# A change to a kernel

A Trainium2 kernel in raw Bass. Each change is traced through the code before it is run; then its result is given, and at the end why.

## The inputs

From the reference program:

~~~python
kernel_name = 'mk_seq_postln_d1_jaxref_r4_5cb9ad'
_drawn_inputs = setup_inputs
def setup_inputs(seed: int=0):
    np.random.seed(seed)
    _w = jnp.asarray
    def _L0_attn_setup():
        import jax, jax.numpy as jnp
        import numpy as np
        B, S, E, H = (2, 512, 256, 16)
        D = E // H
        key = jax.random.key(seed)
        ks = jax.random.split(key, 8)
        hidden_states = jax.random.normal(ks[0], (B, S, E), dtype=jnp.float32)
        Wq = jax.random.normal(ks[1], (E, E), dtype=jnp.float32) * 0.02
        Wk = jax.random.normal(ks[2], (E, E), dtype=jnp.float32) * 0.02
        Wv = jax.random.normal(ks[3], (E, E), dtype=jnp.float32) * 0.02
        bq = jnp.zeros((E,), jnp.float32)
        bk = jnp.zeros((E,), jnp.float32)
        bv = jnp.zeros((E,), jnp.float32)
        eye = jnp.eye(E, dtype=jnp.float32)
        Wfq = eye + jax.random.normal(ks[4], (E, E), dtype=jnp.float32) * 0.02
        Wfk = eye + jax.random.normal(ks[5], (E, E), dtype=jnp.float32) * 0.02
        bfq = jnp.zeros((E,), jnp.float32)
        bfk = jnp.zeros((E,), jnp.float32)
        return dict(hidden_states=hidden_states, Wq=Wq, bq=bq, Wk=Wk, bk=bk, Wv=Wv, bv=bv, Wfq=Wfq, bfq=bfq, Wfk=Wfk, bfk=bfk)
    _L0_attn_in = _L0_attn_setup()
    def _L0_ffn_setup():
        import jax, jax.numpy as jnp
        import numpy as np
        B, S, D, T = (4, 1024, 256, 8)
        key = jax.random.key(seed)
        k1, k2, k3, k4 = jax.random.split(key, 4)
        x = jax.random.normal(k1, (B, S, D), dtype=jnp.float32)
        tile_sigs = jax.random.normal(k2, (T, D), dtype=jnp.float32)
        bound = 1.0 / np.sqrt(D)
        W = jax.random.uniform(k3, (T, D, D), minval=-bound, maxval=bound, dtype=jnp.float32)
        b = jax.random.uniform(k4, (T, D), minval=-bound, maxval=bound, dtype=jnp.float32)
        return {'x': x, 'tile_sigs': tile_sigs, 'W': W, 'b': b}
    _L0_ffn_in = _L0_ffn_setup()
    _d = {'L0_attn_hidden_states': _L0_attn_in['hidden_states'], 'L0_attn_Wq': _L0_attn_in['Wq'], 'L0_attn_bq': _L0_attn_in['bq'], 'L0_attn_Wk': _L0_attn_in['Wk'], 'L0_attn_bk': _L0_attn_in['bk'], 'L0_attn_Wv': _L0_attn_in['Wv'], 'L0_attn_bv': _L0_attn_in['bv'], 'L0_attn_Wfq': _L0_attn_in['Wfq'], 'L0_attn_bfq': _L0_attn_in['bfq'], 'L0_attn_Wfk': _L0_attn_in['Wfk'], 'L0_attn_bfk': _L0_attn_in['bfk'], 'L0_ffn_tile_sigs': _L0_ffn_in['tile_sigs'], 'L0_ffn_W': _L0_ffn_in['W'], 'L0_ffn_b': _L0_ffn_in['b']}
    _x0 = _d['L0_attn_hidden_states']
    _d['L0_attn_hidden_states'] = jax.random.normal(jax.random.fold_in(jax.random.key(seed), 1), (4, 1024, 256), dtype=_x0.dtype)
    del _x0
    return _d
def setup_inputs(seed=0):
    import zlib
    import numpy as np
    out = dict(_drawn_inputs(seed))
    spreads = {'L0_attn_bq': (0.0, 0.8),
     'L0_attn_bk': (0.0, 0.723),
     'L0_attn_bv': (0.0, 0.1),
     'L0_attn_bfq': (0.0, 0.414),
     'L0_attn_bfk': (0.0, 0.8)}
    factors = {'L0_attn_Wq': 3.13, 'L0_attn_Wfq': 3.15}
    for name, (base, spread) in spreads.items():
        noise = np.random.default_rng([zlib.crc32(name.encode()), seed]).standard_normal(out[name].shape)
        drawn = base * np.exp(spread * noise) if base else spread * noise
        out[name] = jnp.asarray(drawn.astype(out[name].dtype))
    for name, factor in factors.items():
        out[name] = (out[name] * factor).astype(out[name].dtype)
    return out
~~~

## The kernel

This version passes the check below. Parts that the changes do not touch are left out, as marked.

~~~python
from contextlib import ExitStack
import concourse.bass as bass
from concourse import mybir
F32 = mybir.dt.float32
F32R = mybir.dt.float32r
F16 = mybir.dt.float16
I32 = mybir.dt.int32
ALU = mybir.AluOpType
ACT = mybir.ActivationFunctionType
AX = mybir.AxisListType.X
P = 128
HEADS = 16
EPS = 1e-5
# ... lines 14 to 30 stand in the diff
def group_slot(g):
    return pair_slot((GROUP_FIRST[g] + GROUP_SIZES[g]) // 2 - 1)
CUTS = [16, 24, 28, 32]
ROW_TILES = [8, 8, 4, 19]
PHASE_FIRST = [sum(ROW_TILES[:k]) for k in range(len(CUTS))]
WORD = 8
WORD_FIRST = [sum(-(-c // WORD) for c in ROW_TILES[:k]) for k in range(len(CUTS) + 1)]
# ... lines 38 to 46 stand in the diff
    return range(n - n % GROUP, min(n - n % GROUP + GROUP, EXPERT_TILES))
def ends_group(n):
    return n == group_of(n)[-1]
def group_cols(n):
    return slice(group_of(n)[0], group_of(n)[-1] + 1)
NORM_SLOTS = []
for _n in range(EXPERT_TILES):
    _slot = c_slot(group_of(_n)[-1]) + 6 + (_n % GROUP) * (2 if _n < PACED - GROUP else 1)
    NORM_SLOTS.append(max([_slot] + [other + 1 for other in NORM_SLOTS[-1:]]))
def norm_slot(n):
    return NORM_SLOTS[n]
def at(slot_of, count, lag=0):
    out = {}
    for i in range(count):
        out.setdefault(slot_of(i) + lag, []).append(i)
    return out
def build(nc, x, xT, Wq, Wk, WfqT, WfkT, WvT, bq, bk, bv, bfq, bfk, sigsT, W, b, out):
    N, E = x.shape
    X = W.shape[0]
    BATCHES = 4
    assert NT == N // P == BATCHES * BATCH and E == 2 * P
    assert EXPERT_TILES == (N + X * (P - 1)) // P == sum(ROW_TILES)
    for cut, first, count in zip(CUTS[:-1], PHASE_FIRST, ROW_TILES):
# ... lines 70 to 73 left out
    ROW = E + 8
    REGION = N + P
    FILL = X * REGION
# ... lines 77 to 83 stand in the diff
            return ctx.enter_context(nc.sbuf_tensor(name, shape, dt))
        def sem(name):
            return ctx.enter_context(nc.semaphore(name))
        def sems(name, n):
            return [sem(f"{name}{i}") for i in range(n)]
        x_sb = sb("x_sb", [P, X_RING, E])
        xT_sb = sb("xT_sb", [P, 2, 2, CHUNK * P])
# ... lines 91 to 97 stand in the diff
        bv_row = sb("bv_row", [P, E])
        w_raw = sb("w_raw", [P, 4, 2, E])
        b_col = sb("b_col", [P, 2, 2])
# ... lines 101 to 104 left out
        before = sb("before", [P, P], F16)
# ... lines 106 to 112 left out
        iota_i = sb("iota_i", [P, 2 * X], I32)
        iota_j = sb("iota_j", [P, MOST], I32)
        j_f = sb("j_f", [P, MOST])
# ... lines 116 to 123 stand in the diff
        ekn = sb("ekn", [P, E_RING, E])
        esum = sb("esum", [P, 2, E])
        gT_sb = sb("gT_sb", [P, 2, E])
        ksum = sb("ksum", [P, 2])
# ... lines 128 to 134 stand in the diff
        stats = sb("stats", [P, NT, 6])
        mv = sb("mv", [P, NT, 2])
        lnv = sb("lnv", [P, NT])
        rstd = sb("rstd", [P, NT])
        nmr = sb("nmr", [P, NT])
        x1 = sb("x1", [P, NT, ROW])
# ... lines 141 to 146 left out
        row_of = sb("row_of", [P, NT], I32)
# ... lines 148 to 165 left out
        xs = sb("xs", [P, XS_RING, ROW])
        xs_id = sb("xs_id", [P, EXPERT_TILES], I32)
        xsT = sb("xsT", [P, 4, 2, P])
        yc = sb("yc", [P, Y_RING, E])
# ... lines 170 to 174 left out
        o_sb = sb("o_sb", [P, Y_RING, E])
        assert X ** WORD <= 1 << 24
        low = [ctx.enter_context(nc.psum_tensor(f"bank{i}", [P, 512], F32)) for i in range(3)]
        pair_banks = ctx.enter_context(nc.psum_tensor("pair_banks", [P, 2, 512], F32))
# ... lines 179 to 185 stand in the diff
        score_ps = bank[6][:, 0:GROUP_MOST * X].rearrange("p (t e) -> p t e", t=GROUP_MOST)
        rank_ps = bank[6][:, GROUP_MOST * X:2 * GROUP_MOST * X].rearrange("p (t e) -> p t e", t=GROUP_MOST)
        count_ps = bank[6][:, 2 * GROUP_MOST * X:2 * GROUP_MOST * X + X]
        gT_ps = bank[7][:, :].rearrange("p (c e) -> p c e", c=2)
        kv_ps = bank[7][:, 0:E].rearrange("p (h e) -> p h e", h=2)
        ksum_ps = bank[7][:, E:E + 2]
        def f_bank(n):
            return n % 2 if n < PHASE_FIRST[-1] else (0, 1, 3)[n % 3]
        def xsT_bank(n):
            return (2, 7)[n % 2] if n < PHASE_FIRST[-1] else (2, 7, 4)[n % 3]
        def last_in_bank(bank_of, n):
            same = [m for m in range(n) if bank_of(m) == bank_of(n)]
            return same[-1] if same else None
        def f_ps(n):
            return bank[f_bank(n)][:, 0:E]
        def xsT_ps(n):
            return bank[xsT_bank(n)][:, 0:E].rearrange("p (c t) -> p c t", c=2)
        wk_loaded, wq_loaded, wv_loaded = sem("wk_loaded"), sem("wq_loaded"), sem("wv_loaded")
# ... lines 204 to 206 left out
        b_widened, fold_ready, fold_high, fold_saved = sem("b_widened"), sem("fold_ready"), sem("fold_high"), sem("fold_saved")
        xT_loaded, x_loaded = sems("xT_loaded", 2), sems("x_loaded", X_RING // CHUNK)
        xTs_high, xTs_ready = sem("xTs_high"), sem("xTs_ready")
        proj_ready, neg_ready, exp_ready = sem("proj_ready"), sem("neg_ready"), sem("exp_ready")
# ... lines 211 to 213 left out
        eT_ready, eT_saved, ctx_ready = sem("eT_ready"), sem("eT_saved"), sem("ctx_ready")
# ... lines 215 to 221 left out
        rows_stored = sems("rows_stored", len(CUTS))
# ... lines 223 to 225 left out
        xs_loaded, xs_id_saved = sems("xs_loaded", XS_RING), sem("xs_id_saved")
# ... lines 227 to 229 left out
        out_stored = sems("out_stored", Y_RING)
# ... lines 231 to 235 left out
        def pair_of(p):
            return slice(2 * p, 2 * p + 2)
        def ring_pair(p, ring):
            return slice(2 * p % ring, 2 * p % ring + 2)
        def esums(t):
            return t // BATCH * (BATCH - 1) + max(t % BATCH, 1)
        def phase_of(cut_list, t):
            return min(k for k, cut in enumerate(cut_list) if t < cut)
        def expert_phase(n):
            return max(k for k, first_n in enumerate(PHASE_FIRST) if first_n <= n)
        def starts_word(n):
            return (n - PHASE_FIRST[expert_phase(n)]) % WORD == 0
        def load_experts(engine, n):
            k = expert_phase(n)
            engine.wait_ge(expert_tab_ready, k + 1)
            w = WORD_FIRST[k] + (n - PHASE_FIRST[k]) // WORD
            return engine.value_load(expert_tab[0:1, w:w + 1], min_val=0, max_val=X ** WORD - 1)
# ... lines 253 to 262 stand in the diff
        tiles_c, norms_c = at(c_slot, EXPERT_TILES), at(norm_slot, EXPERT_TILES)
# ... lines 264 to 270 stand in the diff
        def _(sp):
            def load_xT(c):
                if c >= 2:
                    sp.wait_ge(xTs_ready, CHUNK * (c - 1))
                sp.dma_start(xT_sb[:, c % 2, :, :], halves(xT[:, c * CHUNK * P:(c + 1) * CHUNK * P])
                             ).then_inc(xT_loaded[c % 2], 16)
            def load_x(c):
                ring = X_RING // CHUNK
# ... lines 279 to 286 left out
            sp.dma_start(w_raw[:, 2], halves(Wq)).then_inc(wq_loaded, 16)
            sp.dma_start(w_raw[:, 3], halves(WfqT)).then_inc(wq_loaded, 16)
# ... lines 289 to 294 left out
            for c in range(2, NT // CHUNK):
# ... lines 296 to 306 left out
            for k, (first_n, count) in enumerate(zip(PHASE_FIRST, ROW_TILES)):
                last = k == len(CUTS) - 1
                if last:
# ... lines 310 to 314 left out
                for n in range(first_n, first_n + count):
                    if n % GROUP == 0:
                        start = first_rows(n, GROUP)
                    if n == first_n:
                        sp.wait_ge(rows_stored[k], 16 * (CUTS[k] - (CUTS[k - 1] if k else 0)))
                        if last:
                            sp.wait_ge(pads_stored, 16 * X)
                            sp.wait_ge(fill_stored, 16)
                    if n >= XS_RING and n % GROUP == 0:
                        sp.wait_ge(xs_id_saved, n // GROUP - XS_RING // GROUP + 1)
                    sp.dma_start(xs[:, n % XS_RING, :], rows[bass.ds(start[n % GROUP], P), :]
                                 ).then_inc(xs_loaded[n % XS_RING], 16)
            for slot in range(Y_RING):
                sp.wait_ge(out_stored[slot], 16 * len(range(slot, EXPERT_TILES, Y_RING)))
        @block.gpsimd
        def _(pool):
# ... lines 331 to 357 left out
            pool.iota(x1[:, :, E].bitcast(I32), pattern=[[P, NT]], base=0, channel_multiplier=1).then_inc(consts_v, 1)
# ... lines 359 to 361 left out
            def expert_weights(c):
                pool.wait_ge(wx_loaded, 48)
                v = w_sb[:, c, :].rearrange("p (x e) -> p x e", x=X)[:, :, c * P:(c + 1) * P]
                pool.tensor_tensor(v, v, ident[:, None, :].to_broadcast([P, X, P]), ALU.add).then_inc(w_ready, 1)
            def sum_keys(t):
                b, k = divmod(t, BATCH)
                if k == 0:
                    return
                if k == 1:
                    if b >= 2:
                        pool.wait_ge(kv_ready, b - 1)
                    first_in = ekn[:, (t - 1) % E_RING, :]
# ... lines 374 to 377 left out
                pool.tensor_tensor(esum[:, b % 2, :], first_in, ekn[:, t % E_RING, :], ALU.add).then_inc(esum_ready, 1)
            def scatter_x1(t):
                g = max(g for g in range(len(GROUP_SIZES)) if GROUP_FIRST[g] <= t)
                pool.wait_ge(row_ready, g + 1)
                pool.wait_ge(x1_ready, t + 1)
                pool.indirect_dma_start(
                    out=rows, out_offset=bass.IndirectOffsetOnAxis(ap=row_of[:, t:t + 1], axis=0),
                    in_=x1[:, t, :], in_offset=None, bounds_check=last_row,
                    oob_is_err=False).then_inc(rows_stored[phase_of(CUTS, t)], 16)
            def scatter_out(n):
                pool.wait_ge(xs_id_saved, n // GROUP + 1)
                pool.wait_ge(f_normed, n + 1)
                pool.indirect_dma_start(
                    out=out, out_offset=bass.IndirectOffsetOnAxis(ap=xs_id[:, n:n + 1], axis=0),
# ... lines 392 to 401 stand in the diff
                    scatter_out(n)
        @block.scalar
        def _(act):
            act.dma_start(b_col[:, 0], bk).then_inc(wk_loaded, 16)
            act.dma_start(bf_row[:, 0], in_all(bfk)).then_inc(wk_loaded, 16)
            act.dma_start(b_col[:, 1], bq).then_inc(wq_loaded, 16)
            act.dma_start(bf_row[:, 1], in_all(bfq)).then_inc(wq_loaded, 16)
# ... lines 409 to 417 stand in the diff
                    act.wait_ge(g_done, t - E_RING + 1)
                    act.wait_ge(esum_ready, esums(t - E_RING))
                act.activation(ekn[:, t % E_RING, :], ek[:, t % 2, :], ACT.Copy,
                               scale=rz[:, t % 2:t % 2 + 1]).then_inc(ekn_ready, 1)
            def deviations(p):
                act.wait_ge(mv_ready, p + 1)
                act.activation(lnv[:, pair_of(p)], mv[:, pair_of(p), 1], ACT.Ln, bias=eps[:, 0:1]).then_inc(lnv_ready, 1)
                act.wait_ge(lnv_ready, p + 1)
                act.activation(rstd[:, pair_of(p)], lnv[:, pair_of(p)], ACT.Exp, scale=-0.5).then_inc(rstd_ready, 1)
            def save_x1T(p):
# ... lines 428 to 430 left out
                act.copy(x1T[:, p % 2], x1T_ps).then_inc(x1T_saved, 1)
            def save_gT(b):
                act.wait_ge(g_done, BATCH * (b + 1))
                if b:
                    act.wait_ge(kv_ready, b)
                act.copy(gT_sb[:, :, :], gT_ps).then_inc(gT_saved, 1)
            def normalise(t):
# ... lines 438 to 453 stand in the diff
                    act.wait_ge(f_ready, n - 3)
                act.copy(xsT[:, n % 4], xsT_ps(n)).then_inc(xsT_saved, 1)
                if ends_group(n):
                    first_n, last_n = group_of(n)[0], group_of(n)[-1]
                    act.copy(xs_id[:, group_cols(n)],
                             xs[:, first_n % XS_RING:last_n % XS_RING + 1, E].bitcast(I32)).then_inc(xs_id_saved, 1)
            def expert_deviations(n):
                cols = group_cols(n)
                act.wait_ge(f_mv, n // GROUP + 1)
                act.activation(c_lnv[:, cols], c_mv[:, cols, 1], ACT.Ln, bias=eps[:, 0:1]).then_inc(f_lnv, 1)
                act.wait_ge(f_lnv, n // GROUP + 1)
                act.activation(c_rstd[:, cols], c_lnv[:, cols], ACT.Exp, scale=-0.5).then_inc(f_rstd, 1)
            def normalise_expert(n):
                slot = n % Y_RING
                act.wait_ge(f_nmr, n // GROUP + 1)
                if n >= Y_RING:
                    act.wait_ge(out_stored[slot], 16 * (n // Y_RING))
                act.activation(o_sb[:, slot, :], yc[:, slot, :], ACT.Identity, scale=c_rstd[:, n:n + 1],
# ... lines 472 to 493 stand in the diff
                    if ends_group(n):
                        expert_deviations(n)
                for n in norms_c.get(S, ()):
                    normalise_expert(n)
        @block.vector
        def _(dve):
            def widen(i, loaded):
# ... lines 501 to 507 stand in the diff
                dve.wait_ge(fold_high, i + 1)
                dve.tensor_tensor(wc[:, 1], fold, wc[:, 0], ALU.subtract).then_inc(fold_saved, 1)
                dve.wait_ge(fold_ready, 2 * i + 2)
                dve.tensor_tensor(row[:, :], fold_row_ps, bf_row[:, i], ALU.add).then_inc(fold_saved, 1)
# ... lines 512 to 524 left out
            def split(t):
                part = xT_sb[:, t // CHUNK % 2, :, t % CHUNK * P:(t % CHUNK + 1) * P]
# ... lines 527 to 546 stand in the diff
            def key_values(b):
                dve.wait_ge(kv_ready, b + 1)
                if b >= 2:
                    dve.wait_ge(ctx_ready, BATCH * (b - 1))
# ... lines 551 to 554 left out
                for h in range(2):
                    dve.scalar_tensor_tensor(out=kv_tmp[:, h, :], in0=bv_row[:, h * P:(h + 1) * P],
                                             scalar=ksum[:, h:h + 1], in1=kv_ps[:, h, :],
                                             op0=ALU.mult, op1=ALU.add).then_inc(kv_biased, 1)
# ... lines 559 to 566 left out
            def denominators(p):
                dve.wait_ge(ctx_ready, 2 * p + 2)
                dve.reciprocal(rden[:, p % 2], ctx_pair[:, :, :, P:KVW]).then_inc(rden_ready, 1)
            def divide(p):
                dve.wait_ge(rden_ready, p + 1)
                dve.tensor_tensor(ctxn[:, p % 2].rearrange("p t (h w) -> p (t h) w", w=HW),
                                  ctx_pair[:, :, :, 0:P],
                                  rden[:, p % 2].rearrange("p t c h -> p (t c h)")[:, :, None]
                                  .to_broadcast([P, 2 * HEADS, HW]), ALU.mult).then_inc(ctxn_ready, 1)
            def add_tokens(p):
                dve.wait_ge(ctxn_ready, p + 1)
                if 2 * p >= Y_RING:
                    dve.wait_ge(x1_ready, 2 * p + 2 - Y_RING)
                dve.tensor_tensor(y[:, ring_pair(p, Y_RING), :], ctxn[:, p % 2], x_sb[:, ring_pair(p, X_RING), :],
                                  ALU.add).then_inc(y_ready, 1)
            def statistics(t):
                dve.wait_ge(y_ready, t // 2 + 1)
                dve.bn_stats(stats[:, t, :], y[:, t % Y_RING, :]).then_inc(stats_ready, 1)
            def moments(p):
                dve.wait_ge(stats_ready, 2 * p + 2)
                dve.bn_aggr(mv[:, 2 * p, :], stats[:, 2 * p, :])
                dve.bn_aggr(mv[:, 2 * p + 1, :], stats[:, 2 * p + 1, :]).then_inc(mv_ready, 1)
# ... lines 589 to 592 left out
            def route(g):
                size, hot = GROUP_SIZES[g], onehot[:, g % 2, 1:1 + GROUP_SIZES[g], :]
                dve.wait_ge(scored, (GROUP_FIRST[g] + size) // 2)
                dve.tensor_reduce(best[:, 0:size], score_ps[:, 0:size, :], AX, ALU.max).then_inc(best_ready, 1)
                yield
                dve.wait_ge(best_ready, g + 1)
                dve.tensor_tensor(is_best[:, 0:size, :], score_ps[:, 0:size, :],
                                  best[:, 0:size, None].to_broadcast([P, size, X]),
                                  ALU.is_equal).then_inc(is_best_ready, 1)
                yield
                dve.wait_ge(is_best_ready, g + 1)
                dve.tensor_tensor(is_best[:, 0:size, :], is_best[:, 0:size, :], falling[:, 0:size, :],
                                  ALU.mult).then_inc(ranked_best, 1)
                yield
                dve.wait_ge(ranked_best, g + 1)
                dve.tensor_reduce(first[:, 0:size], is_best[:, 0:size, :], AX, ALU.max).then_inc(first_ready, 1)
                yield
                dve.wait_ge(first_ready, g + 1)
                if g >= 2:
                    dve.wait_ge(rank_ready, g - 1)
                dve.tensor_tensor(hot, falling[:, 0:size, :], first[:, 0:size, None].to_broadcast([P, size, X]),
                                  ALU.is_equal).then_inc(onehot_ready, 1)
            def place(g):
# ... lines 616 to 618 left out
                with nc.allow_low_precision(reason="whole numbers below 2048 are exact"):
                    dve.tensor_reduce(onehot[:, 1 - g % 2, 0, :],
                                      onehot[:, g % 2, 0:1 + size, :].rearrange("p t x -> p x t"),
                                      AX, ALU.add).then_inc(carry_ready, 1)
                yield
                dve.wait_ge(at_row_ready, g + 1)
                with nc.allow_low_precision(reason="row numbers are whole"):
                    dve.tensor_reduce(row_of[:, GROUP_FIRST[g]:GROUP_FIRST[g] + size], at_row[:, 0:size, :],
                                      AX, ALU.add).then_inc(row_ready, 1)
# ... lines 628 to 633 left out
            def tables(k):
                J, first_n, last = ROW_TILES[k], PHASE_FIRST[k], k == len(CUTS) - 1
# ... lines 636 to 653 left out
                step(dve.tensor_tensor_scan(tile_end[:, :], ones_x[:, :], avail[:, :], 0.0, ALU.mult, ALU.add))
# ... lines 655 to 668 left out
                step(dve.tensor_reduce(off_f[:, 0:whole], skipped[:, 0:whole, :], AX, ALU.add))
                yield
                stepped()
                step(dve.scalar_tensor_tensor(out=off_f[:, 0:whole], in0=off_f[:, 0:whole], scalar=base[:, 0:1],
                                              in1=j_f[:, 0:whole], op0=ALU.add, op1=ALU.add))
# ... lines 674 to 677 left out
                step(dve.tensor_reduce(exp_f[:, 0:whole], past[:, 0:whole, :], AX, ALU.add))
# ... lines 679 to 687 left out
                step(dve.tensor_reduce(packed_f[:, 0:words], packed[:, 0:whole].rearrange("p (k i) -> p k i", i=WORD),
                                       AX, ALU.add))
# ... lines 690 to 693 left out
                if not last:
# ... lines 695 to 697 left out
                    step(dve.tensor_tensor(taken[:, :], taken[:, :], used[:, :], ALU.add))
# ... lines 699 to 703 left out
            def add_bias(n, word):
                dve.wait_ge(f_ready, n + 1)
                if n >= Y_RING:
                    dve.wait_ge(f_normed, n - Y_RING + 1)
                dve.tensor_tensor(yc[:, n % Y_RING, :], f_ps(n), bias_sb[:, expert_columns(word, n)],
                                  ALU.add).then_inc(f_biased, 1)
            def expert_shifts(n):
                cols = group_cols(n)
                dve.wait_ge(f_rstd, n // GROUP + 1)
                dve.scalar_tensor_tensor(out=c_nmr[:, cols], in0=c_mv[:, cols, 0], scalar=-1.0,
                                         in1=c_rstd[:, cols], op0=ALU.mult, op1=ALU.mult).then_inc(f_nmr, 1)
            def expert_statistics(n):
                dve.wait_ge(f_biased, n + 1)
                dve.bn_stats(c_stats[:, n, :], yc[:, n % Y_RING, :]).then_inc(f_stats, 1)
            def expert_moments(n):
                for i in group_of(n):
                    dve.wait_ge(f_stats, i + 1)
                    last = dve.bn_aggr(c_mv[:, i, :], c_stats[:, i, :])
                last.then_inc(f_mv, 1)
            dve.wait_ge(consts_v, 7)
# ... lines 724 to 779 stand in the diff
                    if starts_word(n):
                        word = load_experts(dve, n)
                    add_bias(n, word)
                for n in tiles_c.get(S - 4, ()):
# ... lines 784 to 786 left out
                for n in tiles_c.get(S - 5, ()):
# ... lines 788 to 790 left out
        def _(pe):
            def fold(i, loaded):
                pe.wait_ge(loaded, 64)
                for c in range(2):
                    for m in range(2):
                        last = pe.matmul(fold_ps[:, c * E:(c + 1) * E], w_raw[:, 2 * i, m, c * P:(c + 1) * P],
                                         w_raw[:, 2 * i + 1, m, :], start=(m == 0), stop=(m == 1))
                last.then_inc(fold_ready, 1)
                pe.wait_ge(b_widened, i + 1)
                for m in range(2):
                    last = pe.matmul(fold_row_ps, b_wide[:, i, m, :], w_raw[:, 2 * i + 1, m, :],
                                     start=(m == 0), stop=(m == 1))
                last.then_inc(fold_ready, 1)
            def keep_warm(count):
# ... lines 805 to 818 stand in the diff
                if t % CHUNK == 0:
                    ring = X_RING // CHUNK
# ... lines 821 to 825 left out
                for c in range(2):
                    last = pe.matmul(gT_ps[:, c, :], x_sb[:, t % X_RING, c * P:(c + 1) * P], ekn[:, t % E_RING, :],
                                     start=(k == 0 and c == 0), stop=(k == BATCH - 1), skip_group_check=True)
                last.then_inc(g_done, 1)
            def key_values(b):
# ... lines 831 to 837 left out
                pe.wait_ge(esum_ready, (b + 1) * (BATCH - 1))
                for h in range(2):
                    last = pe.matmul(ksum_ps[:, h:h + 1], esum[:, b % 2, h * P:(h + 1) * P], one_col[:, :],
# ... lines 841 to 847 stand in the diff
                    last = pe.transpose(eT_ps[:, c, :], eq[:, t % E_RING, c * P:(c + 1) * P], ident[:, :])
                last.then_inc(eT_ready, 1)
            def contexts(t):
                pe.wait_ge(eT_saved, t + 1)
                if t >= 2:
                    pe.wait_ge(ctxn_ready, t // 2)
# ... lines 854 to 860 stand in the diff
                pe.wait_ge(x1_ready, 2 * p + 2)
                if p:
                    pe.wait_ge(x1T_saved, p)
                for t in range(2):
                    for c in range(2):
                        last = pe.transpose(x1T_ps[:, t, c, :], x1[:, 2 * p + t, c * P:(c + 1) * P], ident[:, :])
                last.then_inc(x1T_ready, 1)
            def scores(p):
                g = max(g for g in range(len(GROUP_SIZES)) if GROUP_FIRST[g] <= 2 * p)
                pe.wait_ge(x1T_saved, p + 1)
                if p == 0:
# ... lines 872 to 878 stand in the diff
                    for c in range(2):
                        last = pe.matmul(score_ps[:, 2 * p + t - GROUP_FIRST[g], :], x1T[:, p % 2, t, c, :],
                                         sign[:, c, :], start=(c == 0), stop=(c == 1))
                last.then_inc(scored, 1)
# ... lines 883 to 896 left out
            def counts(k):
                g = CUT_GROUP[k]
                pe.wait_ge(carry_ready, g + 1)
                pe.wait_ge(at_row_ready, g + 1)
                pe.matmul(count_ps, ones[:, :], onehot[:, 1 - g % 2, 0, :], start=True, stop=True
                          ).then_inc(count_ready, 1)
            def expert_transposes(n):
                pe.wait_ge(xs_loaded[n % XS_RING], 16 * (n // XS_RING + 1))
# ... lines 905 to 907 left out
                elif xsT_bank(n) == 7:
                    pe.wait_ge(kv_biased, 2 * BATCHES)
                elif xsT_bank(n) == 2:
                    pe.wait_ge(eT_saved, NT)
                else:
                    pe.wait_ge(ctxn_ready, PAIRS)
                for c in range(2):
                    last = pe.transpose(xsT_ps(n)[:, c, :], xs[:, n % XS_RING, c * P:(c + 1) * P], ident[:, :])
                last.then_inc(xsT_ready, 1)
            def expert_products(n, word):
                pe.wait_ge(xsT_saved, n + 1)
                m = last_in_bank(f_bank, n)
# ... lines 920 to 926 stand in the diff
                    last = pe.matmul(f_ps(n), xsT[:, n % 4, c, :], w_sb[:, c, expert_columns(word, n)],
                                     start=(c == 0), stop=(c == 1))
                last.then_inc(f_ready, 1)
            pe.wait_ge(ones_ready, 1)
# ... lines 931 to 964 stand in the diff
                    expert_transposes(n)
                for n in tiles_c.get(S - 2, ()):
# ... lines 967 to 969 left out
def kernel(**inputs):
# ... lines 971 to 973 left out
    a = {k.split("_", 2)[2]: np.asarray(v) for k, v in inputs.items()}
    B, S, E = a["hidden_states"].shape
# ... lines 976 to 986 left out
    aps = {k: nc.dram_tensor(f"in_{k}", v.shape, mybir.dt.from_np(v.dtype), kind="ExternalInput").ap()
           for k, v in laid.items()}
    out = nc.dram_tensor("out", (B * S, E), F32, kind="ExternalOutput").ap()
# ... lines 990 to 992 left out
~~~

## The check

Each version is built for the chip and then run in the instruction-level simulator with its race detector on. The run must end, and the outputs must be finite and agree with the reference within bounds. A version can fail by a data race, a semaphore race, a deadlock, NaN or inf, wrong values, a read of memory that it has not written, or a refusal by the build. The simulator fills memory that was never written with NaN and refuses most reads of bytes that still belong to an earlier tile.

## Change 1, to the kernel above

~~~diff
--- before.py
+++ after.py
@@ -14,17 +14,34 @@
 BATCH = 8
 CHUNK = 4
 NT = 32
-def front_slot(t):
-    return 2 * t
+def order():
+    batches = [range(BATCH * b, BATCH * b + BATCH) for b in range(NT // BATCH)]
+    fronts = [("k", t) for t in batches[0]]
+    for b, batch in enumerate(batches):
+        after = [("k", t) for t in batches[b + 1]] if b + 1 < len(batches) else []
+        fronts += after[:2]
+        after = after[2:]
+        for t in batch:
+            fronts.append(("q", t))
+            if t % 2:
+                fronts += after[:1]
+                after = after[1:]
+        fronts += after
+    return fronts
+FRONTS = order()
+KEY_SLOT = [FRONTS.index(("k", t)) for t in range(NT)]
+QUERY_SLOT = [FRONTS.index(("q", t)) for t in range(NT)]
+def key_slot(t):
+    return KEY_SLOT[t]
+def query_slot(t):
+    return QUERY_SLOT[t]
 def pair_slot(p):
-    return 4 * p + 20
-def ctx_slot(t):
-    return pair_slot(t // 2) + (1 if t % 2 == 0 else 3)
+    return query_slot(2 * p + 1) + 1
 def kv_slot(b):
-    return front_slot(BATCH * b + BATCH - 1) + 5
+    return key_slot(BATCH * b + BATCH - 1) + 5
 def g_slot(t):
     b = t // BATCH
-    return max(front_slot(t) + 3, kv_slot(b - 1) + 2 if b else 0)
+    return max(key_slot(t) + 3, kv_slot(b - 1) + 2 if b else 0)
 GROUP_SIZES = [8, 4, 4, 4, 4, 4, 4]
 GROUP_FIRST = [sum(GROUP_SIZES[:g]) for g in range(len(GROUP_SIZES))]
 GROUP_MOST = max(GROUP_SIZES)
@@ -38,9 +55,9 @@
 EXPERT_TILES = 39
 GROUP = 4
 CUT_GROUP = [max(g for g in range(len(GROUP_SIZES)) if GROUP_FIRST[g] < c) for c in CUTS]
-EARLY_SLOT = 72
-PACED = 12
-SLOTS = 150
+EARLY_SLOT = 58
+PACED = 8
+SLOTS = 130
 def c_slot(n):
     return EARLY_SLOT + 2 * n if n < PACED else EARLY_SLOT + 2 * PACED + n - PACED
 def group_of(n):
@@ -77,7 +94,7 @@
     WORDS = WORD_FIRST[-1]
     MOST = 24
     PAIRS = NT // 2
-    XT_RING, X_RING, E_RING, ET_RING, Y_RING, XS_RING = 4, 16, 4, 11, 8, 8
+    XT_RING, X_RING, E_RING, Y_RING, XS_RING = 11, 16, 4, 8, 8
     rows = nc.dram_tensor("routed_rows", (FILL + P, ROW), F32, kind="Internal").ap()
     with ExitStack() as ctx:
         def sb(name, shape, dt=F32):
@@ -91,7 +108,8 @@
         xTs = sb("xTs", [P, XT_RING, 2, 2, P], F32R)
         w_sb = sb("w_sb", [P, 2, X * E])
         bias_sb = sb("bias_sb", [P, X * E])
-        wkq = sb("wkq", [P, 2, 2, 2, E], F32R)
+        wkc = sb("wkc", [P, 2, 2, E], F32R)
+        wqc = sb("wqc", [P, 2, 2, E], F32R)
         wvT_sb = sb("wvT_sb", [P, 2, E])
         bk_row = sb("bk_row", [P, E])
         bq_row = sb("bq_row", [P, E])
@@ -116,8 +134,8 @@
         falling = sb("falling", [P, GROUP_MOST, X])
         place_value = sb("place_value", [P, WORD])
         filler = sb("filler", [P, ROW])
-        neg_s = sb("neg_s", [P, 3, 2, E])
-        neg_max = sb("neg_max", [P, 3, 2])
+        neg_s = sb("neg_s", [P, 3, E])
+        neg_max = sb("neg_max", [P, 3])
         ek = sb("ek", [P, 2, E])
         zsum = sb("zsum", [P, 2])
         rz = sb("rz", [P, 2])
@@ -128,7 +146,7 @@
         kv_tmp = sb("kv_tmp", [P, 2, P])
         kvd = sb("kvd", [P, 2, 2, KVW])
         eq = sb("eq", [P, E_RING, E])
-        eT_sb = sb("eT_sb", [P, ET_RING, 2, P])
+        eT_sb = sb("eT_sb", [P, E_RING, 2, P])
         rden = sb("rden", [P, 2, 2, 2, HH])
         ctxn = sb("ctxn", [P, 2, 2, E])
         y = sb("y", [P, Y_RING, E])
@@ -179,7 +197,7 @@
         high = [ctx.enter_context(nc.psum_tensor(f"bank{i}", [P, 512], F32)) for i in range(5, 8)]
         bank = low + [pair_banks[:, i, :] for i in range(2)] + high
         fold_ps, fold_row_ps = bank[2][:, :], bank[6][:, 0:E]
-        proj_ps = [bank[i][:, :].rearrange("p (k e) -> p k e", k=2) for i in range(2)]
+        proj_ps = [bank[i][:, 0:E] for i in range(2)]
         eT_ps = bank[2][:, 0:E].rearrange("p (c t) -> p c t", c=2)
         ctx_pair = pair_banks[:, :, 0:2 * KVW].rearrange("p t (h e) -> p t h e", h=2)
         x1T_ps = bank[5][:, :].rearrange("p (t c n) -> p t c n", t=2, c=2)
@@ -253,10 +271,8 @@
         def expert_columns(word, n):
             bits, i = X.bit_length() - 1, (n - PHASE_FIRST[expert_phase(n)]) % WORD
             return bass.ds(((word >> (bits * i)) & (X - 1)) * E, E)
-        def projected(t):
-            return t + 2 if t else 1
-        splits = at(front_slot, NT, -2)
-        fronts, ctxs = at(front_slot, NT), at(ctx_slot, NT)
+        splits = at(key_slot, NT, -3)
+        keys, queries = at(key_slot, NT), at(query_slot, NT)
         pairs = at(pair_slot, PAIRS)
         groups = at(group_slot, len(GROUP_SIZES))
         gs, kvs = at(g_slot, NT), at(kv_slot, BATCHES)
@@ -264,7 +280,7 @@
         cut_at = {group_slot(g): k for k, g in enumerate(CUT_GROUP)}
         def scatter_slot(t):
             g = max(g for g in range(len(GROUP_SIZES)) if GROUP_FIRST[g] <= t)
-            return group_slot(g) + 15 + t - GROUP_FIRST[g]
+            return group_slot(g) + 13 + t - GROUP_FIRST[g]
         scatters = at(scatter_slot, NT)
         block = ctx.enter_context(nc.Block())
         @block.sync
@@ -392,10 +408,10 @@
                     in_=o_sb[:, n % Y_RING, :], in_offset=None, bounds_check=last_token,
                     oob_is_err=False).then_inc(out_stored[n % Y_RING], 16)
             for S in range(SLOTS):
-                for t in fronts.get(S - 3, ()):
+                for t in keys.get(S - 3, ()):
                     sum_keys(t)
-                if S in (36, 38):
-                    expert_weights((S - 36) // 2)
+                if S in (38, 39):
+                    expert_weights(S - 38)
                 for t in scatters.get(S, ()):
                     scatter_x1(t)
                 for n in norms_c.get(S, ()):
@@ -409,9 +425,9 @@
             act.preload_act_table_set("natural_log_exp_and_others")
             def save_eT(t):
                 act.wait_ge(eT_ready, t + 1)
-                if t >= ET_RING:
-                    act.wait_ge(ctx_ready, t - ET_RING + 1)
-                act.copy(eT_sb[:, t % ET_RING], eT_ps).then_inc(eT_saved, 1)
+                if t >= E_RING:
+                    act.wait_ge(ctx_ready, t - E_RING + 1)
+                act.copy(eT_sb[:, t % E_RING], eT_ps).then_inc(eT_saved, 1)
             def scale_keys(t):
                 act.wait_ge(rz_ready, t + 1)
                 if t >= E_RING:
@@ -438,16 +454,17 @@
                 act.wait_ge(nmr_ready, t // 2 + 1)
                 act.activation(x1[:, t, 0:E], y[:, t % Y_RING, :], ACT.Identity, scale=rstd[:, t:t + 1],
                                bias=nmr[:, t:t + 1]).then_inc(x1_ready, 1)
-            def key_exponents(t):
-                act.wait_ge(neg_ready, 2 * t + 1)
-                act.activation(ek[:, t % 2, :], neg_s[:, t % 3, 0, :], ACT.Exp, scale=-1.0,
-                               bias=neg_max[:, t % 3, 0:1], accum_out=zsum[:, t % 2:t % 2 + 1]).then_inc(exp_ready, 1)
-            def query_exponents(t):
-                act.wait_ge(neg_ready, 2 * t + 2)
-                if t >= E_RING:
-                    act.wait_ge(eT_ready, t - E_RING + 1)
-                act.activation(eq[:, t % E_RING, :], neg_s[:, t % 3, 1, :], ACT.Exp, scale=-1.0,
-                               bias=neg_max[:, t % 3, 1:2]).then_inc(exp_ready, 1)
+            def exponents(i, kind, t):
+                act.wait_ge(neg_ready, i + 1)
+                if kind == "k":
+                    act.activation(ek[:, t % 2, :], neg_s[:, i % 3, :], ACT.Exp, scale=-1.0,
+                                   bias=neg_max[:, i % 3:i % 3 + 1],
+                                   accum_out=zsum[:, t % 2:t % 2 + 1]).then_inc(exp_ready, 1)
+                else:
+                    if t >= E_RING:
+                        act.wait_ge(eT_ready, t - E_RING + 1)
+                    act.activation(eq[:, t % E_RING, :], neg_s[:, i % 3, :], ACT.Exp, scale=-1.0,
+                                   bias=neg_max[:, i % 3:i % 3 + 1]).then_inc(exp_ready, 1)
             def save_xsT(n):
                 act.wait_ge(xsT_ready, n + 1)
                 if n >= 4:
@@ -472,22 +489,21 @@
                                bias=c_nmr[:, n:n + 1]).then_inc(f_normed, 1)
             act.wait_ge(consts_v, 7)
             for S in range(SLOTS):
-                for p in pairs.get(S - 7, ()):
+                for p in pairs.get(S - 6, ()):
                     deviations(p)
-                for t in fronts.get(S - 1, ()):
+                for t in keys.get(S - 1, ()):
                     scale_keys(t)
-                for t in fronts.get(S - 3, ()):
+                for t in queries.get(S - 2, ()):
                     save_eT(t)
-                for p in pairs.get(S - 10, ()):
+                for p in pairs.get(S - 8, ()):
                     save_x1T(p)
                 for b in kvs.get(S + 1, ()):
                     save_gT(b)
-                for p in pairs.get(S - 8, ()):
+                for p in pairs.get(S - 7, ()):
                     normalise(2 * p)
                     normalise(2 * p + 1)
-                for t in fronts.get(S, ()):
-                    key_exponents(t)
-                    query_exponents(t)
+                if S < len(FRONTS):
+                    exponents(S, *FRONTS[S])
                 for n in tiles_c.get(S - 1, ()):
                     save_xsT(n)
                 for n in tiles_c.get(S - 5, ()):
@@ -501,7 +517,7 @@
                 dve.wait_ge(loaded, 64)
                 dve.tensor_copy(b_wide[:, i], b_col[:, i, :, None].to_broadcast([P, 2, P])).then_inc(b_widened, 1)
             def save_fold(i, row):
-                wc = wkq[:, :, :, i, :]
+                wc = (wkc, wqc)[i]
                 fold = fold_ps.rearrange("p (c f) -> p c f", c=2)
                 dve.wait_ge(fold_ready, 2 * i + 1)
                 dve.tensor_copy(wc[:, 0], fold).then_inc(fold_high, 1)
@@ -527,20 +543,20 @@
                 if t % CHUNK == 0:
                     dve.wait_ge(xT_loaded[t // CHUNK % 2], 16 * (t // CHUNK // 2 + 1))
                 if t >= XT_RING:
-                    dve.wait_ge(proj_ready, t - XT_RING + 2)
+                    dve.wait_ge(proj_ready, query_slot(t - XT_RING) + 1)
                 dve.tensor_copy(xTs[:, t % XT_RING, 0], part).then_inc(xTs_high, 1)
                 dve.wait_ge(xTs_high, t + 1)
                 dve.tensor_tensor(xTs[:, t % XT_RING, 1], part, xTs[:, t % XT_RING, 0],
                                   ALU.subtract).then_inc(xTs_ready, 1)
-            def maximum(t, i):
-                dve.wait_ge(proj_ready, projected(t) + (1 if i and not t else 0))
-                if t >= 3:
-                    dve.wait_ge(exp_ready, 2 * (t - 3) + 2)
-                dve.tensor_tensor_reduce(neg_s[:, t % 3, i, :], proj_ps[t % 2][:, i, :], (bk_row, bq_row)[i][:, :],
-                                         -1.0, 3.0e38, ALU.add, ALU.min,
-                                         neg_max[:, t % 3, i:i + 1]).then_inc(neg_ready, 1)
+            def maximum(i, kind, t):
+                dve.wait_ge(proj_ready, i + 1)
+                if i >= 3:
+                    dve.wait_ge(exp_ready, i - 2)
+                row = bk_row if kind == "k" else bq_row
+                dve.tensor_tensor_reduce(neg_s[:, i % 3, :], proj_ps[i % 2], row[:, :], -1.0, 3.0e38,
+                                         ALU.add, ALU.min, neg_max[:, i % 3:i % 3 + 1]).then_inc(neg_ready, 1)
             def key_scale(t):
-                dve.wait_ge(exp_ready, 2 * t + 1)
+                dve.wait_ge(exp_ready, key_slot(t) + 1)
                 if t >= 2:
                     dve.wait_ge(ekn_ready, t - 1)
                 dve.reciprocal(rz[:, t % 2:t % 2 + 1], zsum[:, t % 2:t % 2 + 1]).then_inc(rz_ready, 1)
@@ -724,56 +740,57 @@
             widen(0, wk_loaded)
             split(0)
             save_fold(0, bk_row)
+            split(1)
+            split(2)
             dve.wait_ge(fold_saved, 2)
-            maximum(0, 0)
-            widen(1, wq_loaded)
-            split(1)
-            save_fold(1, bq_row)
-            dve.wait_ge(fold_saved, 4)
             routing, table, word = iter(()), iter(()), None
             for S in range(SLOTS):
+                for g in groups.get(S - 10, ()):
+                    routing = route(g)
                 for g in groups.get(S - 12, ()):
-                    routing = route(g)
-                for g in groups.get(S - 14, ()):
                     routing = place(g)
-                if S - 16 in cut_at:
-                    table = tables(cut_at[S - 16])
-                for t in fronts.get(S - 1, ()):
+                if S - 14 in cut_at:
+                    table = tables(cut_at[S - 14])
+                for t in keys.get(S - 1, ()):
                     key_scale(t)
                 for b in kvs.get(S - 1, ()):
                     key_values(b)
                 for p in pairs.get(S - 4, ()):
                     denominators(p)
                 next(routing, None)
+                for t in splits.get(S, ()):
+                    if t >= 3:
+                        split(t)
                 for p in pairs.get(S - 4, ()):
                     divide(p)
                 next(routing, None)
                 next(table, None)
                 for p in pairs.get(S - 5, ()):
+                    statistics(2 * p)
+                    statistics(2 * p + 1)
+                next(routing, None)
+                if S < len(FRONTS):
+                    maximum(S, *FRONTS[S])
+                next(table, None)
+                for p in pairs.get(S - 4, ()):
                     add_tokens(p)
                 next(routing, None)
-                for p in pairs.get(S - 7, ()):
+                for p in pairs.get(S - 5, ()):
+                    moments(p)
+                for p in pairs.get(S - 6, ()):
                     shifts(p)
-                for p in pairs.get(S - 6, ()):
-                    statistics(2 * p)
-                    statistics(2 * p + 1)
                 next(table, None)
                 next(routing, None)
-                for t in fronts.get(S, ()):
-                    if t:
-                        maximum(t, 0)
-                    maximum(t, 1)
-                next(routing, None)
-                for p in pairs.get(S - 6, ()):
-                    moments(p)
-                for t in splits.get(S, ()):
-                    if t >= 2:
-                        split(t)
-                next(table, None)
                 if S == 1:
                     signs()
+                if S == 2:
                     tables_start()
-                if S - 16 == group_slot(CUT_GROUP[-1]):
+                if S == 4:
+                    widen(1, wq_loaded)
+                if S == 6:
+                    save_fold(1, bq_row)
+                    dve.wait_ge(fold_saved, 4)
+                if S - 14 == group_slot(CUT_GROUP[-1]):
                     for _ in table:
                         pass
                 for n in tiles_c.get(S - 3, ()):
@@ -805,14 +822,16 @@
                 for _ in range(count):
                     pe.matmul(bank[2][:, :], ones[:, :], ones[:, None, :].to_broadcast([P, 4, P]),
                               start=True, stop=True)
-            def project(t, part):
-                pe.wait_ge(xTs_ready, t + 1)
-                if t >= 2:
-                    pe.wait_ge(neg_ready, 2 * (t - 2) + 2)
+            def project(i, kind, t):
+                weights = wkc if kind == "k" else wqc
+                if kind == "k":
+                    pe.wait_ge(xTs_ready, t + 1)
+                if i >= 2:
+                    pe.wait_ge(neg_ready, i - 1)
                 for xi, wi in ((0, 0), (0, 1), (1, 0)):
                     for c in range(2):
-                        last = pe.matmul(proj_ps[t % 2][:, part, :], xTs[:, t % XT_RING, xi, c, :],
-                                         wkq[:, wi, c, part, :], start=(xi + wi + c == 0), stop=((xi, c) == (1, 1)))
+                        last = pe.matmul(proj_ps[i % 2], xTs[:, t % XT_RING, xi, c, :], weights[:, wi, c, :],
+                                         start=(xi + wi + c == 0), stop=((xi, c) == (1, 1)))
                 last.then_inc(proj_ready, 1)
             def key_products(t):
                 b, k = divmod(t, BATCH)
@@ -841,7 +860,7 @@
                                      start=True, stop=True)
                 last.then_inc(kv_ready, 1)
             def query_transposes(t):
-                pe.wait_ge(exp_ready, 2 * t + 2)
+                pe.wait_ge(exp_ready, query_slot(t) + 1)
                 if t:
                     pe.wait_ge(eT_saved, t)
                 for c in range(2):
@@ -854,7 +873,7 @@
                 if t % BATCH == 0:
                     pe.wait_ge(kvd_ready, 3 * (t // BATCH + 1))
                 for h in range(2):
-                    last = pe.matmul(ctx_pair[:, t % 2, h, :], eT_sb[:, t % ET_RING, h, :],
+                    last = pe.matmul(ctx_pair[:, t % 2, h, :], eT_sb[:, t % E_RING, h, :],
                                      kvd[:, t // BATCH % 2, h, :], start=True, stop=True)
                 last.then_inc(ctx_ready, 1)
             def token_transposes(p):
@@ -872,7 +891,7 @@
                     pe.wait_ge(sign_ready, 1)
                 if g:
                     pe.wait_ge(at_row_ready, g)
-                counted = len([k for k in range(len(CUTS)) if group_slot(CUT_GROUP[k]) + 15 < pair_slot(p) + 11])
+                counted = len([k for k in range(len(CUTS)) if group_slot(CUT_GROUP[k]) + 13 < pair_slot(p) + 9])
                 if counted:
                     pe.wait_ge(count_read, counted)
                 for t in range(2):
@@ -920,7 +939,7 @@
                 if m is not None:
                     pe.wait_ge(f_biased, m + 1)
                 elif f_bank(n) < 2:
-                    pe.wait_ge(neg_ready, 2 * NT)
+                    pe.wait_ge(neg_ready, len(FRONTS))
                 else:
                     pe.wait_ge(ctxn_ready, PAIRS)
                 for c in range(2):
@@ -931,34 +950,31 @@
             keep_warm(9)
             fold(0, wk_loaded)
             pe.wait_ge(fold_saved, 1)
-            project(0, 0)
-            pe.wait_ge(fold_saved, 2)
-            fold(1, wq_loaded)
-            pe.wait_ge(fold_saved, 4)
-            pe.wait_ge(neg_ready, 1)
-            project(0, 1)
             pe.wait_ge(consts_v, 7)
             word = None
             for S in range(SLOTS):
-                for t in fronts.get(S, ()):
-                    if t:
-                        project(t, slice(0, 2))
+                if S == 6:
+                    fold(1, wq_loaded)
+                if S < len(FRONTS):
+                    if FRONTS[S] == ("q", 0):
+                        pe.wait_ge(fold_saved, 4)
+                    project(S, *FRONTS[S])
                 for t in gs.get(S, ()):
                     key_products(t)
-                for t in fronts.get(S - 3, ()):
+                for t in queries.get(S - 2, ()):
                     query_transposes(t)
-                for t in ctxs.get(S, ()):
+                for t in queries.get(S - 4, ()):
                     contexts(t)
+                for p in pairs.get(S - 8, ()):
+                    token_transposes(p)
                 for p in pairs.get(S - 9, ()):
-                    token_transposes(p)
-                for p in pairs.get(S - 11, ()):
                     scores(p)
                 for b in kvs.get(S, ()):
                     key_values(b)
-                for g in groups.get(S - 13, ()):
+                for g in groups.get(S - 11, ()):
                     ranks(g)
-                if S - 15 in cut_at:
-                    counts(cut_at[S - 15])
+                if S - 13 in cut_at:
+                    counts(cut_at[S - 13])
                 for n in tiles_c.get(S, ()):
                     if n == 0:
                         pe.wait_ge(w_ready, 2)
~~~

### Trace

1. The diff, in order.
- `order()` builds FRONTS, and `key_slot`, `query_slot`, `pair_slot`, `kv_slot` and `g_slot` derive from it.
- EARLY_SLOT goes 72→58, PACED 12→8, SLOTS 150→130.
- XT_RING goes 4→11; ET_RING goes away and `eT_sb` uses E_RING = 4.
- `wkq` is split into `wkc` and `wqc`; `neg_s`/`neg_max` lose a dimension; `proj_ps` becomes 256 columns of banks 0 and 1.
- The scatter offset goes 15→13. Pool takes `keys`, with expert_weights at slots 38 and 39.
- ACT: `save_eT` ring, one `exponents` per slot, new lags.
- DVE: the `split` wait, `maximum`, `key_scale`, a new order of work, fold 1 moved to S = 4 and 6.
- PE: `project(i, kind, t)`, the `query_transposes` wait, contexts at query+4, `neg_ready >= len(FRONTS)`, fold 1 at S = 6, new lags.

2. FRONTS by hand. k0..k7 take slots 0–7. Each of b = 0, 1, 2 adds 16 entries. For b = 0: k8 8, k9 9, q0 10, q1 11, k10 12, q2 13, q3 14, k11 15, q4 16, q5 17, k12 18, q6 19, q7 20, k13 21, k14 22, k15 23. For b = 1, q8 is 26, q15 36, k23 39. For b = 2, k24 is 40, q16 42, k31 55. For b = 3, q24..q31 take 56–63. The length is 64.

3. Is `wkc` written before project(0)? PE waits `fold_saved` 1, which comes on the subtract behind `fold_high`, and `xTs_ready` 1. Both halves are in place. `bk_row` is covered by `dve.wait_ge(fold_saved, 2)` before the loop.

4. Does fold 1 overwrite bank 2 or bank 6 while fold 0 is read? The bank 2 read ended at `fold_saved` 1, which PE waited for. The bank 6 write waits `b_widened` 2, and DVE issues widen(1) at S = 4, after its own wait on `fold_saved` 2. PE at S = 6 needs only that widen, and DVE at S = 6 reaches save_fold(1) after maximum(6). q0 at slot 10 waits `fold_saved` 4. Ordered, with no cycle.

5. XT_RING = 11. split(11) runs at slot 15−3 = 12 and waits `proj_ready` query_slot(0)+1 = 11, from project(10). split(16) at 21 waits for q5, slot 17. split(31) at 52 waits for q20, slot 48. Every producer is earlier. Keys use `xTs` before the query of the same token, so the query's increment covers both readers.

6. Projection, maximum, exponent chain. project(i) waits `neg_ready` i−1, so maximum(i−2) has released bank i%2. maximum(i) waits `exp_ready` i−2, so exponent i−3 has released `neg_s` slot i%3. exponents(i) waits `neg_ready` i+1. Counts match for i = 0, 3, 63.

7. The key ring. scale_keys(8) at 9 needs g(4), slot 7; scale_keys(12) at 19 needs g(8), slot 14; scale_keys(20) at 35 needs g(16), slot 30; scale_keys(31) at 56 needs g(27), slot 50. No inversion.

8. The `eT_sb` ring of 4. save_eT(4) at 18 waits `ctx_ready` 1 from contexts(0), slot 14. save_eT(28) at 62 needs contexts(24), slot 60. No inversion from this ring itself.

9. Contexts against kvd. contexts(t) opens each batch with `pe.wait_ge(kvd_ready, 3 * (t // BATCH + 1))`. DVE key_values(b) runs one slot after kv_slot(b) and waits `kv_ready` b+1, which PE key_values(b) increments. kv_slot is 12, 28, 44, 60. contexts(0) is at 14, contexts(8) at 30, contexts(16) at 46: all follow. contexts(24) is at 56+4 = 60, the same slot as PE key_values(3). In the PE loop `for t in queries.get(S - 4, ())` stands before `for b in kvs.get(S, ())`. So PE would wait for `kvd_ready` 12 while the key_values(3) it depends on sits behind that wait. The kvd increments are left out, but batch 3's can only follow `kv_ready` 4. That is a cycle at slot 60: PE → DVE → PE.

10. Does anything stop PE before slot 60? The expert tiles now start at EARLY_SLOT = 58. At S = 58 PE runs expert_transposes(0). `xsT_bank(0)` is 2, nothing earlier uses that bank for xsT, so the printed branch is `pe.wait_ge(eT_saved, NT)`, i.e. 32. `eT_saved` 32 needs save_eT(31), which waits `eT_ready` 32 from query_transposes(31). PE issues that at query_slot(31)+2 = 65. At slot 58 PE has issued query_transposes only up to t = 24 (slot 56+2). The wait is for PE's own later instruction. The engine queue pulls only LDWEIGHTS ahead, as the Trainium skill states on the tensor engine; matmuls stay in program order, and a semaphore cannot be raised by an instruction behind the wait. In the old schedule transposes(31) stood at 62+3 = 65 and the expert tiles began at 72.

11. expert_products(0), at slot 60, has the same form: `f_bank(0)` is 0, no predecessor, so `pe.wait_ge(neg_ready, len(FRONTS))` = 64. maximum(63) needs `proj_ready` 64 from PE's project(63), at slot 63. This is a third cycle, behind the first.

12. Could an earlier fault pre-empt these? The pair chain for p = 0: pair_slot 12, contexts(1) at 15, denominators and divide at 16, statistics and moments at 17, deviations and shifts at 18, normalise at 19, token transposes at 20, scores at 21. contexts(2) at 17 waits `ctxn_ready` 1, from DVE at 16. Each producer is at an earlier slot or earlier in the same one. x tokens 16–19 are needed by g(16) at 30, and the tokens they replace are added by slot 19. The exact sync queue waits are left out. New operands are fp32 PSUM reads by DVE with one PSUM input, and 256-column matmuls inside one bank, both legal. SBUF growth in `xTs` is 7×2 KiB per partition, against 7 KiB freed in `eT_sb` and 3 KiB in `neg_s`; the total cannot be formed from the printed lines.

13. Weighing. The front pipeline is consistent up to about slot 57. Then PE reaches `eT_saved >= 32` at slot 58 with seven query transposes still behind it. That stop holds on every schedule, and two more cycles stand at slot 60. No value reaches an output before it. A space refusal is only a remote alternative. The forecast is a deadlock, met first in expert_transposes(0).

Verdict before the run: it deadlocks (chance of passing: 3 in 100).

### Result

The version deadlocked.

~~~text
DeadlockException: Deadlock detected!
simulate(): machine quiescent with 21 timeline(s) still parked — deadlock:
  Core 0: PE waits for ACT, ACT waits for PE.
  Core 0: PE is stuck at I-4620 (Matmult, kernel.py:934): eT_saved (Sem138) is 25 and must be >= 32. ACT I-1603 (TensorCopy, kernel.py:430) would add 1, but comes 1 instruction after I-1602, where ACT is stuck; 6 more instructions would add to it.
  Core 0: ACT is stuck at I-1602 (EventSemaphore, just before kernel.py:430): eT_ready (Sem137) is 25 and must be >= 26. PE I-4632 (Matmult, kernel.py:867) would add 1, but comes
~~~

## Trying a fix

Step 10 found it: expert_transposes(0) stops PE with `eT_saved` 25 below 32; ACT needs `eT_ready` 26. Step 9's cycle needs key_values before contexts. Likewise scores(14) at 71 needs `at_row_ready` 6, likely behind ranks(5), later that slot. The message is cut.

~~~diff
--- before.py
+++ after.py
@@ -38,4 +38,6 @@
 def pair_slot(p):
     return query_slot(2 * p + 1) + 1
+def score_slot(p):
+    return pair_slot(p) + (12 if p >= 14 else 9)
 def kv_slot(b):
     return key_slot(BATCH * b + BATCH - 1) + 5
@@ -47,5 +49,5 @@
 GROUP_MOST = max(GROUP_SIZES)
 def group_slot(g):
-    return pair_slot((GROUP_FIRST[g] + GROUP_SIZES[g]) // 2 - 1)
+    return score_slot((GROUP_FIRST[g] + GROUP_SIZES[g]) // 2 - 1) - 9
 CUTS = [16, 24, 28, 32]
 ROW_TILES = [8, 8, 4, 19]
@@ -56,5 +58,5 @@
 GROUP = 4
 CUT_GROUP = [max(g for g in range(len(GROUP_SIZES)) if GROUP_FIRST[g] < c) for c in CUTS]
-EARLY_SLOT = 58
+EARLY_SLOT = 66
 PACED = 8
 SLOTS = 130
@@ -275,4 +277,5 @@
         keys, queries = at(key_slot, NT), at(query_slot, NT)
         pairs = at(pair_slot, PAIRS)
+        score_pairs = at(score_slot, PAIRS)
         groups = at(group_slot, len(GROUP_SIZES))
         gs, kvs = at(g_slot, NT), at(kv_slot, BATCHES)
@@ -892,5 +895,5 @@
                 if g:
                     pe.wait_ge(at_row_ready, g)
-                counted = len([k for k in range(len(CUTS)) if group_slot(CUT_GROUP[k]) + 13 < pair_slot(p) + 9])
+                counted = len([k for k in range(len(CUTS)) if group_slot(CUT_GROUP[k]) + 13 < score_slot(p)])
                 if counted:
                     pe.wait_ge(count_read, counted)
@@ -964,12 +967,12 @@
                 for t in queries.get(S - 2, ()):
                     query_transposes(t)
+                for b in kvs.get(S, ()):
+                    key_values(b)
                 for t in queries.get(S - 4, ()):
                     contexts(t)
                 for p in pairs.get(S - 8, ()):
                     token_transposes(p)
-                for p in pairs.get(S - 9, ()):
+                for p in score_pairs.get(S, ()):
                     scores(p)
-                for b in kvs.get(S, ()):
-                    key_values(b)
                 for g in groups.get(S - 11, ()):
                     ranks(g)
~~~

Transposes(31) and its save are at slot 65, tile 0 at 66. DVE's key_values(3) at 61 frees contexts(24). Scores(14) moves to 74, after place(5) at 72 and table 2 starting at 74; the last group becomes 67. The last normalisation is slot 120, inside 130. Left-out waits in save_x1T and ranks, and the number of yields in tables within seven slots, remain the main risks; the built version already met the space limit. Chance of passing: 80 in 100.

The patched version passed the check.

The pass bears out tile 0 at slot 66, behind transposes(31) at 65, so the patch cures the deadlock; no chip ran it. Of the earlier tile start, 58 against 72, it gives up eight slots. Pairs 14 and 15 are scored three slots later. The last normalisation is at slot 121, not 120, because `NORM_SLOTS` puts each one at least a slot after the one before; that is still inside 130. That hunk rests on the left-out increment of `at_row_ready`, and neither it nor the move of `key_values` was tested alone, so no run shows either to be necessary.

## Why change 1 failed

The deciding rule is that a PE wait cannot be met by an instruction that PE issues later. It comes from the order of the code and is borne out by the message. The Trainium skill's tensor-engine page lets PE pull only LDWEIGHTS ahead, so a chip would hang too (not run). Before the change the slots protected these lines: last transpose at 65, first tile at 72.

The trace in hindsight. The forecast was right, and step 10 decided it.

One side remark is false. Step 4 says PE at S = 6 "needs only that widen"; `fold` also has `pe.wait_ge(loaded, 64)`, here on `wq_loaded`. It changes nothing.

Steps 9 and 11 name further cycles that the first run never reached. The patched version has neither: `key_values(3)` stands before `contexts(24)` in slot 60, and `expert_products(0)` is at slot 68, after `project(63)`.

Step 12 followed the pair chain for p = 0 alone. Queries of the last batch stand one slot apart, so `scores(14)` falls at 71, beside `ranks(5)`, and waits for `at_row_ready` 6. A cycle there is likely, but the increment is in left-out lines and no run reached it.

The run reaching tile 0 at slot 58 supports steps 3 to 8 up to that slot. Their later instances, such as `save_eT(28)` at 62 and i = 63, ran in the patched version, which passed. Step 12 also left the sync queue and the SBUF total open; the build succeeded, and no sync wait stopped the patched version.

To carry over. When a retimed slot schedule moves later-phase work earlier, compare each wait on an in-order queue, the whole-phase ones (`NT`, `len(FRONTS)`) first, with the slot, and the order within the slot, at which that same queue issues the last instruction the count depends on.
